# A change to a kernel

A Trainium2 kernel in raw Bass. Each change is traced through the code before it is run; then its result is given, and at the end why.

## The inputs

The reference program's inputs, by name, type and shape:

~~~text
x: float32 [32, 128, 128]
ctx_1024: float32 [32, 128, 128]
mask_1x1xSxS2_ik0: int32 [1, 1, 128, 128]
L0_attn_Wq: float32 [128, 128]
L0_attn_bq: float32 [128]
L0_attn_Wk: float32 [32, 128]
L0_attn_bk: float32 [32]
L0_attn_Wv: float32 [32, 128]
L0_attn_bv: float32 [32]
L0_attn_Wo: float32 [128, 128]
L0_attn_bo: float32 [128]
L0_xattn_w_q: float32 [128, 128]
L0_xattn_b_q: float32 [128]
L0_xattn_w_k: float32 [128, 128]
L0_xattn_b_k: float32 [128]
L0_xattn_w_v: float32 [128, 128]
L0_xattn_b_v: float32 [128]
L0_xattn_w_o: float32 [128, 128]
L0_xattn_b_o: float32 [128]
L0_ffn_sg_w: float32 [256, 128]
L0_ffn_su_w: float32 [256, 128]
L0_ffn_sd_w: float32 [128, 256]
L0_ffn_router_w: float32 [8, 128]
L0_ffn_routing_bias: float32 [8]
L0_ffn_wg: float32 [8, 256, 128]
L0_ffn_wu: float32 [8, 256, 128]
L0_ffn_wd: float32 [8, 128, 256]
L1_attn_Wq: float32 [1024, 128]
L1_attn_Wk: float32 [1024, 128]
L1_attn_Wv: float32 [1024, 128]
L1_attn_Wo: float32 [128, 1024]
L1_attn_rel_bias: float32 [32, 16]
L1_xattn_Wq: float32 [128, 128]
L1_xattn_bq: float32 [128]
L1_xattn_Wk: float32 [128, 128]
L1_xattn_bk: float32 [128]
L1_xattn_Wv: float32 [128, 128]
L1_xattn_bv: float32 [128]
L1_xattn_Wo: float32 [128, 128]
L1_xattn_bo: float32 [128]
L1_ffn_router_w: float32 [128, 8]
L1_ffn_w1: float32 [8, 128, 128]
L1_ffn_w2: float32 [8, 128, 128]
L1_ffn_shared_gate_up: float32 [128, 256]
L1_ffn_shared_down: float32 [128, 128]
L1_ffn_shared_gate_w: float32 [128, 1]
~~~

## The kernel

This version passes the check below. Parts that the changes do not touch are left out, as marked.

~~~python
from contextlib import ExitStack
from dataclasses import dataclass
from typing import Callable
import numpy as np
import concourse.bass as bass
from concourse import mybir
ALU = mybir.AluOpType
ACT = mybir.ActivationFunctionType
AX = mybir.AxisListType
F32 = mybir.dt.float32
F32R = mybir.dt.float32r
BF16 = mybir.dt.bfloat16
I32 = mybir.dt.int32
B, S, D = 32, 128, 128
H, HD = 16, 8
G = 2
NG = B // G
GT = G * S
RING = 4
PAIRS = 2
HU = H // PAIRS // 2
PARTS = 3
WINDOWS = ((0, PARTS), (1, PARTS), (2, PARTS))
ROWS = sum(hi - lo for lo, hi in WINDOWS) * HD
HALVES = 2
HH = H // HALVES
BASE = 64
TILE, SLOT = 32, 16
SHIFT = 2
FA, SA, LA, MA, VA = 5, 4, 3, 3, 3
EPS = 1e-5
class At:
    STEPS = G * RING
    def __init__(self, reg, k):
        self.reg, self.k = reg, k
    def batch(self, mul, add=0):
        if self.reg is None:
            return self.k * mul + add
        return self.reg * (self.STEPS * mul) + (self.k * mul + add)
    def group(self, mul, add=0):
        if self.reg is None:
            return (self.k // G) * mul + add
        return self.reg * (self.STEPS // G * mul) + ((self.k // G) * mul + add)
    def turn(self, mul, add=0, ahead=0):
        k = (self.k + ahead) // self.STEPS + add
        return mul * k if self.reg is None else self.reg * mul + mul * k
    def pair(self, mul, ahead=0, add=0):
        k = (self.k // G + ahead) // 2 + add
        return mul * k if self.reg is None else self.reg * (self.STEPS // G // 2 * mul) + mul * k
    def has(self, lo, hi):
        return self.reg is not None or lo <= self.k <= hi
def need(engine, semaphore, value):
    if isinstance(value, int) and value <= 0:
        return
    engine.wait_ge(semaphore, value)
def apart(engine, t, turns):
    if t.reg is not None:
        engine.sem_inc(turns, 1)
# ... lines 59 to 102 left out
def joined_steps(engine, lead, lead_emit, emit, first, loops, last, handed=None, ask=0):
# ... lines 104 to 125 left out
        self.lead = None
    def steps(self):
        return range(self.lead.first, self.lead.begun)
class Prepare:
    LATE = 2
    PIECES = 4
    def __init__(self, splits=(), folds=(), by_rel=None):
        self.splits, self.folds, self.by_rel = splits, folds, by_rel
    def cuts(self, n):
        at = [n * i // self.PIECES for i in range(self.PIECES + 1)]
# ... lines 136 to 146 left out
    def load(self, engine, step, of_steps, pieces, loaded):
        each = -(-len(pieces) // of_steps)
        for staging, source in pieces[step * each:(step + 1) * each]:
            engine.dma_start(staging, source).then_inc(loaded, 16)
# ... lines 151 to 154 left out
    def load_bias(self, sp, by_rel_stored, bias_loaded):
        _, by_rel_dram, bias = self.by_rel
        sp.wait_ge(by_rel_stored, 16)
        for h in range(KVH):
            sp.dma_start(bias[:, h % 2, h // 2, :], bass.AP(by_rel_dram, h * S * RELS + S - 1, [[RELS - 1, S], [1, S]])).then_inc(bias_loaded, 16)
        sp.wait_ge(bias_loaded, 16 * KVH)
    def take_hi(self, nc, act, i, early_loaded, late_loaded, hi_made):
# ... lines 162 to 166 left out
        nc.scalar.copy(hi, whole).then_inc(hi_made, 1)
    def take_lo(self, nc, pool, i, hi_made, lo_made):
        whole, hi, lo = self.split_pieces()[i]
        pool.wait_ge(hi_made, i + 1)
        nc.gpsimd.tensor_tensor(lo, whole, hi.bitcast(F32), ALU.subtract).then_inc(lo_made, 1)
# ... lines 172 to 182 left out
class Norm:
    SLOTS = 8
    def __init__(self, nc, ctx):
        def sb(label, shape):
            return ctx.enter_context(nc.sbuf_tensor(label, shape, F32))
# ... lines 188 to 199 left out
    def aggregate(self, nc, slot):
        return nc.vector.bn_aggr(self.moments[:, slot, :], self.stats[:, slot, :])
    def finish(self, nc, pool, slot, batch, n, var_ready, count, finished, step=None, moments=None, var_eps=None):
# ... lines 203 to 214 left out
    def take_stats(self, nc, x_sb, slot, batch):
        return nc.vector.bn_stats(self.stats[:, slot, :], row(x_sb, batch))
def row(x_sb, batch):
    return x_sb[:, bass.ds(batch, 1), :].rearrange("s a d -> s (a d)")
class Opening:
    PIECES = (0, 4, 8, 16, 24, 32)
    def __init__(self, nc, sem, ctx, a, x_sb, norm, ident, identb, by_rel):
        def sb(label, shape, dt=F32):
            return ctx.enter_context(nc.sbuf_tensor(f"load_{label}", shape, dt))
        self.a, self.x_sb, self.norm, self.ident, self.identb, self.by_rel = a, x_sb, norm, ident, identb, by_rel
# ... lines 225 to 230 left out
        self.ident_step, self.stats_taken, self.moments_ready = sem("ident_step"), sem("stats_taken"), sem("moments_ready")
        self.var_ready, self.rstd_ready = sem("var_ready"), sem("rstd_ready")
# ... lines 233 to 239 left out
    def load_x(self, sp, i):
        these = self.batches(i)
        part = slice(these.start, these.stop)
        sp.dma_start(self.x_sb[:, part, :], self.a["x"][part].rearrange("b s d -> s b d")).then_inc(self.x_loaded[i], 16)
# ... lines 244 to 246 left out
    def place_ones(self, engine, QK):
        engine.wait_ge(self.ones_ready, 1)
        for p in range(RING):
            for half in range(HALVES):
                at = half * BASE + ROWS
                engine.dma_start(QK[p][at:at + SHIFT, 1], self.ones[:]).then_inc(self.ones_placed, 16)
    def make_ident(self, nc, pool):
# ... lines 254 to 259 left out
        nc.gpsimd.tensor_copy(self.identb[:], ident[:]).then_inc(ident_step, 1)
        pool.wait_ge(ident_step, 3)
    def finish(self, nc, pool, i):
        these = self.batches(i)
        pool.wait_ge(self.moments_ready, i + 1)
        self.norm.finish(nc, pool, these.start, these.start, len(these), self.var_ready, i + 1, self.rstd_ready, None, self.moments, self.var_eps)
    def take_stats(self, nc, dve, i):
        dve.wait_ge(self.x_loaded[i], 16)
        for b in self.batches(i):
            last = nc.vector.bn_stats(self.stats[:, b, :], row(self.x_sb, b))
        last.then_inc(self.stats_taken, 1)
        dve.wait_ge(self.stats_taken, i + 1)
        for b in self.batches(i):
            last = nc.vector.bn_aggr(self.moments[:, b, :], self.stats[:, b, :])
        last.then_inc(self.moments_ready, 1)
# ... lines 275 to 284 left out
    def keep_table(self, nc, act, ps_rel):
        act.wait_ge(self.rel_made, 1)
        nc.scalar.copy(self.by_rel[:], ps_rel).then_inc(self.rel_ready, 1)
def head_attention(nc, sem, name, x_sb, norm, ident, identb, QK, layers, mask, scale, prepare, opening, make_lead, staging, make_follow, handed):
    with ExitStack() as ctx:
        tiles = ExitStack()
        def sb(label, shape, dt=F32):
            return tiles.enter_context(nc.sbuf_tensor(f"{name}_{label}", shape, dt))
        def psum(label, shape, dt=F32):
            return tiles.enter_context(nc.psum_tensor(f"{name}_{label}", shape, dt))
        ps_max = psum("ps_max", [S, 2, HU * S])
        ps_xv = psum("ps_xv", [D, 2, GT])
        ps_exp = psum("ps_exp", [S, 2, HU * S])
        ps_qk = psum("ps_qk", [D, 2, GT])
        ps_pv = psum("ps_pv", [S, 512])
        ps_out = psum("ps_out", [S, 4, 128])
        lead = None if make_lead is None else make_lead(tiles, ps_max, ps_exp, ps_pv, ps_out, ps_xv, ps_qk)
        NL = len(layers)
        NB_ALL, NG_ALL = NL * B, NL * NG
        kv_src = [source for _, source in layers]
        wq, wk, wv, wo = ([sb(f"w{c}{i}", [D, D]) for i in range(NL)] for c in "qkvo")
        bq, bk, bv = ([sb(f"b{c}{i}", [D, 1]) for i in range(NL)] for c in "qkv")
        bo = [sb(f"bo{i}", [S, D]) for i in range(NL)]
        xn = sb("xn", [S, G, D])
        xnT = [sb(f"xnT{p}", [D, GT]) for p in range(RING)]
        kvT = [sb(f"kvT{p}", [D, GT]) for p in range(RING)]
        qk_full = sb("qk_full", [D, 2, GT])
# ... lines 312 to 319 stand in the diff
        oT_spread = sb("oT_spread", [D, 2, S])
        o_tok = sb("o_tok", [S, H, HD])
        oT = sb("oT", [D, S])
        qk_dram = [nc.dram_tensor(f"{name}_qk_parts{p}", (2, PARTS, D, GT), BF16) for p in range(RING)]
        ps_shiftT = ps_qk[0:SHIFT * H, 0, 0:S // 2].bitcast(BF16)
        o_spread = ps_pv[:, 0:2 * S].rearrange("q (h d) -> q h d", d=SLOT)
        masked = mask is not None
# ... lines 327 to 335 left out
        turns_sp, turns_pool, turns_dve = sem("turns_sp"), sem("turns_pool"), sem("turns_dve")
        loaded, qk_loaded = [sem(f"loaded{i}") for i in range(NL)], [sem(f"qk_loaded{i}") for i in range(NL)]
        mask_step = sem("mask_step")
        moments_ready, var_ready, rstd_ready = sem("moments_ready"), sem("var_ready"), sem("rstd_ready")
        v_zeroed, v_filled = sem("v_zeroed"), sem("v_filled")
        prep_early, prep_late, prep_folds = sem("prep_early"), sem("prep_late"), sem("prep_folds")
        prep_hi, prep_lo, prep_fold = sem("prep_hi"), sem("prep_lo"), sem("prep_fold")
        by_rel_stored, bias_loaded = sem("by_rel_stored"), sem("bias_loaded")
        xn_ready = sem("xn_ready")
# ... lines 345 to 350 stand in the diff
        v_ready = sem("v_ready")
        split_step = sem("split_step")
        qk_stored = [sem.keep(f"qk_stored{p}") for p in range(2)]
# ... lines 354 to 360 stand in the diff
        shift_placed = [sem(f"shift_placed{p}") for p in range(2)]
        exp_scored = sem("exp_scored")
        exp_done = sem("exp_done")
        pv_done = sem("pv_done")
        spread_ready = sem("spread_ready")
        spread_turned = sem("spread_turned")
        recip_ready = sem("recip_ready")
        o_ready = sem("o_ready")
        oT_made = sem("oT_made")
        oT_ready = sem("oT_ready")
        y_made = sem("y_made")
        x_biased = sem("x_biased")
        x_done = sem("x_done")
        stats_taken = sem("stats_taken")
        LOADS = 4 + 3 * masked
        N_SPLIT = 4 + masked
        SPLITS = N_SPLIT + 4
        FIRST, LAST = -2 * FA - 1, NB_ALL + 2
# ... lines 379 to 382 left out
        LATE_SPLIT, FOLDS = (NB_ALL - 11, NB_ALL - 7) if NL > 1 else (WORK + 10, NB_ALL - 12)
        CLEAR = NB_ALL - CLEARS + 1
        FRONTS = {NB_ALL - 4: (-1,), NB_ALL - 3: (0, 1), NB_ALL - 2: (2, 3), NB_ALL - 1: (4,), NB_ALL: (5,), NB_ALL + 2: (6,)}
        OPEN_POOL, OPEN_DVE = {1 - 2 * FA: 3, 3 - 2 * FA: 4}, {FIRST: 2, FIRST + 1: 3, FIRST + 2: 4}
        SPLIT_PIECES = prepare.n_early()
        def normed(engine, group):
            engine.wait_ge(rstd_ready, norm.SLOTS // G + NG_ALL - NG + (group + 1) * MG // G)
        def over(engine):
            engine.wait_ge(x_done, NB_ALL)
# ... lines 392 to 394 left out
        def slot(t, ahead=0):
            return (t.k // G + ahead) % RING
        def layer_of(t, group):
            return min((t.k // G + group) // NG, NL - 1)
        def layer_at(t, batch):
            return min((t.k + batch) // B, NL - 1)
        def kv_of(t, group):
            return xnT if kv_src[layer_of(t, group)] is None else kvT
        def rows_of(half, n):
# ... lines 404 to 409 stand in the diff
            w = layers[i][0]
            for dst, src in ((wq, w["q"]), (wk, w["k"]), (bq, w["bq"]), (bk, w["bk"])):
                engine.dma_start(dst[i][:], src).then_inc(qk_loaded[i], 16)
        def load_vo_weights(engine, i):
            w = layers[i][0]
            for dst, src in ((wv, w["v"]), (wo, w["o"]), (bv, w["bv"]), (bo, w["bo"])):
                engine.dma_start(dst[i][:], src).then_inc(loaded[i], 16)
        def sp_program(sp):
            if kv_src[0] is not None:
                sp.dma_start(kvT[0][:], kv_src[0][:, 0:GT]).then_inc(kv_loaded[0], 16)
            if opening is not None:
                for i in range(len(Opening.PIECES) - 1):
                    opening.load_x(sp, i)
                opening.place_ones(sp, QK)
# ... lines 424 to 428 left out
            if masked:
                sp.dma_start(mask_in[:, 0, :], mask[0]).then_inc(loaded[0], 16)
                for r in range(2):
                    sp.dma_start(mask_in[r * BASE:(r + 1) * BASE, 1, :], mask[1][(1 - r) * BASE:(2 - r) * BASE, :]).then_inc(loaded[0], 16)
# ... lines 433 to 435 left out
            def emit(t):
                if t.has(-2 * LA, 2 * NG_ALL - 1 - 2 * LA):
                    p, half = slot(t, LA), t.k % 2
                    if half == 0:
                        if opening is not None and t.k == -2 * LA:
                            sp.wait_ge(opening.ones_placed, 16 * HALVES * RING)
                        sp.wait_ge(qk_stored[p % 2], t.pair(16, LA, 1))
                        apart(sp, t, turns_sp)
                        need(sp, exp_scored, t.batch(PAIRS))
                        apart(sp, t, turns_sp)
                    row = 0
                    for lo, hi in WINDOWS:
                        n = (hi - lo) * HD
                        source = bass.AP(qk_dram[p], half * HH * GT, [[H * GT, n], [(PARTS + lo) * D * GT, 2], [1, HH * GT]])
                        sp.dma_start(QK[p][half * BASE + row:half * BASE + row + n].rearrange("r c h t -> r c (h t)"), source).then_inc(qk_placed[p], 16)
                        row += n
                if t.has(1 - MA, NB_ALL - MA):
                    p, j = (t.k + MA - 1) // G % RING, (t.k + MA - 1) % G
# ... lines 454 to 462 stand in the diff
                    need(sp, v_made, t.group(1, FA + 2 - RING))
                    apart(sp, t, turns_sp)
                    need(sp, qk_made, t.group(1, FA + 2 - RING))
                    apart(sp, t, turns_sp)
                    sp.dma_start(kvT[p][:], kv_src[to][:, bass.ds(t.group(GT, (FA + 1 - to * NG) * GT), GT)]).then_inc(kv_loaded[p], 16)
                if t.reg is None and prepare.splits and t.k in LATE_LOAD:
# ... lines 469 to 475 left out
                if t.reg is None and t.k == NB_ALL - 2 and follow.sp_tables is not None:
# ... lines 477 to 479 left out
        def pool_program(pool):
            pool.sem_inc(rstd_ready, norm.SLOTS // G)
# ... lines 482 to 493 left out
            def split(t):
# ... lines 495 to 498 left out
                for c in range(2):
                    pool.wait_ge(qk_ready, t.group(2, FA * 2 + c + 1))
# ... lines 501 to 503 left out
                    def did(ins):
                        nonlocal a
                        a += 1
                        ins.then_inc(split_step, 1)
                        pool.wait_ge(split_step, t.group(SPLITS, FA * SPLITS + a))
# ... lines 509 to 521 left out
            def emit(t):
                even = t.k % 2 == 0
                if masked and t.reg is None and t.k == FIRST:
                    pool.wait_ge(mask_step, 8)
                if not even and t.has(1 - 2 * FA, 2 * NG_ALL - 1 - 2 * FA):
                    split(t)
                    of = layer_of(t, FA)
                    if t.k == 2 * (of * NG - FA) + 1:
                        pool.wait_ge(loaded[of], 16 * LOADS)
                    pool.wait_ge(xn_ready, t.group(1, FA + 1))
                    xg = x_sb[:, bass.ds(t.group(G, (FA - of * NG) * G), G), :]
                    nc.gpsimd.tensor_tensor(xg, xg, bo[of][:].unsqueeze(1).to_broadcast([S, G, D]), ALU.add).then_inc(x_biased, 1)
                if opening is not None and t.reg is None and t.k in OPEN_POOL:
                    opening.finish(nc, pool, OPEN_POOL[t.k])
                if even and t.has(4, NB_ALL + 2):
                    pool.wait_ge(moments_ready, t.group(1, -1))
# ... lines 538 to 553 left out
        def dve_program(dve):
# ... lines 555 to 559 left out
            def read_masks():
                nc.vector.memset(ones[:], 1.0).then_inc(mask_step, 1)
                dve.wait_ge(loaded[0], 16 * LOADS)
# ... lines 563 to 574 left out
            def normalise(t):
                need(dve, xnT_made, t.group(1, FA + 1))
                if layer_of(t, FA + 1) > 0:
                    dve.wait_ge(rstd_ready, t.group(1, FA + 2 - NG + norm.SLOTS // G))
                    apart(dve, t, turns_dve)
                elif lead is not None and t.reg is None and t.k <= 1:
                    dve.wait_ge(lead.rstd_ready, norm.SLOTS // G + (NG if t.k == 1 else t.k // G + FA + 2))
                elif opening is not None and t.reg is None and t.k < LOOPS[0][0]:
                    dve.wait_ge(opening.rstd_ready, 1 + opening.piece_of(min(t.k - FIRST + 1, B - 1) if t.k < LOOPS[0][0] - 2 else B - 1))
                for j in range(G):
                    last = norm.normalise(nc, xn[:, j, :], x_sb, t.group(G, (FA + 1 - layer_of(t, FA + 1) * NG) * G + j))
                last.then_inc(xn_ready, 1)
            def maxima(t, v):
# ... lines 588 to 636 stand in the diff
                    if t.k == NB_ALL - 1:
                        follow.dve_logits(dve)
                    if t.k == NB_ALL:
                        follow.dve_choose(dve)
                    if t.k == NB_ALL + 1:
                        follow.dve_combine(dve)
            def lead_emit(t):
# ... lines 644 to 648 left out
        def act_program(act):
# ... lines 650 to 652 left out
            def exponents(t, v):
                act.wait_ge(exp_scored, t.batch(PAIRS, v + 1))
                need(act, pv_done, t.batch(PAIRS, -PAIRS + v + 1))
                nc.scalar.activation(E[:, :, heads_of(v), :], ps_exp[:].rearrange("k a (h q) -> k a h q", h=HU), ACT.Exp,
                                     scale=scale).then_inc(exp_done, 1)
            def emit(t):
                now, nxt, prev = t.has(0, NB_ALL - 1), t.has(1 - MA, NB_ALL - MA), t.has(1, NB_ALL)
# ... lines 660 to 674 stand in the diff
                    act.wait_ge(xnT_made, t.group(1, FA + 1))
                    need(act, qk_made, t.group(1, FA + 1 - RING))
                    need(act, v_made, t.group(1, FA + 1 - RING))
# ... lines 678 to 703 stand in the diff
                    act.wait_ge(opening.rel_ready, 1)
                    prepare.spread_bias(act, by_rel_stored)
                if t.reg is None and WORK <= t.k < WORK + 16 and prepare.folds:
                    prepare.load(act, t.k - WORK, 16, prepare.sources(prepare.folds), prep_folds)
                if opening is not None and t.reg is None and t.k == FIRST + 7:
                    opening.keep_table(nc, act, ps_pv[:, 0:RELS])
                if t.reg is None and prepare.splits:
# ... lines 711 to 714 left out
                if t.reg is None:
                    if t.k == NB_ALL - 3:
# ... lines 717 to 723 left out
            follow.act(act)
        def pe_program(pe):
            if opening is not None:
                pe.wait_ge(opening.ident_step, 3)
            def count_masks():
                pe.wait_ge(mask_step, 3)
                nc.tensor.matmul(ps_xv[:, 0, 0:S], ones[:], keep[:, 1, :], start=True, stop=True).then_inc(mask_step, 1)
# ... lines 731 to 737 stand in the diff
                if t.k == 0:
                    pe.wait_ge(lead.pT_ready, B)
                    pe.wait_ge(lead.v_ready, NG)
                    pe.wait_ge(lead.o_ready, B)
                if t.k == 1:
                    pe.wait_ge(lead.x_done, B)
            def scores(t, v):
                with_max, with_exp = t.has(-MA, NB_ALL - MA - 1), t.has(0, NB_ALL - 1)
                q_of, e_of = (t.k + MA) // G % RING, slot(t)
                max_of, exp_of = (slice(j * S, (j + 1) * S) for j in ((t.k + MA) % G, t.k % G))
                if with_max:
                    if v == 0:
                        pe.wait_ge(qk_placed[q_of], t.turn(96, 1, MA))
                    need(pe, max_taken, t.batch(PAIRS, MA * PAIRS + v))
                if with_exp:
                    if v == 0:
                        pe.wait_ge(shift_placed[t.k % 2], t.group(32, 32))
                    need(pe, exp_done, t.batch(PAIRS, v))
                for half in range(HALVES):
                    for r in range(2):
                        here, there = slice(r * BASE, (r + 1) * BASE), slice((1 - r) * BASE, (2 - r) * BASE)
                        if masked and with_max:
                            nc.tensor.matmul(ps_max[here, half, :].rearrange("q (h k) -> q h k", h=HU), identb[here, here],
                                             drop_q[here].unsqueeze(1).to_broadcast([BASE, HU, S]), start=True, stop=False, skip_group_check=True)
                        if masked and with_exp:
                            nc.tensor.matmul(ps_exp[there, 1 - half, :].rearrange("k (h q) -> k h q", h=HU), identb[here, here],
                                             drop_k[here].unsqueeze(1).to_broadcast([BASE, HU, S]), start=True, stop=False, skip_group_check=True)
                for half in range(HALVES):
                    for i in range(HU):
# ... lines 767 to 771 left out
                        if with_exp:
                            rows = rows_of(1 - half, ROWS + SHIFT)
                            last_exp = nc.tensor.matmul(ps_exp[:, 1 - half, i * S:(i + 1) * S], QK[e_of][rows, 1, h, exp_of], QK[e_of][rows, 0, h, exp_of],
# ... lines 775 to 779 left out
            def values(t, v, back):
                p, j = (t.k - back) // G % RING, (t.k - back) % G
                if v == 0:
                    pe.wait_ge(v_ready, t.group(1, 1))
                    need(pe, o_ready, t.batch(1, -back))
                pe.wait_ge(exp_done, t.batch(PAIRS, v + 1 - PAIRS * back))
                for half in range(HALVES):
                    for i in range(HU):
                        h = v * HU + i
                        window = (half * HH + h) * TILE + half * SLOT
                        last = nc.tensor.matmul(ps_pv[TILE * i:TILE * (i + 1), v * S:(v + 1) * S], V[p][:, j, window:window + TILE], E[:, half, h, :],
                                                start=half == 0, stop=half == 1, skip_group_check=True)
                last.then_inc(pv_done, 1)
            def transpose_x(t):
                pe.wait_ge(xn_ready, t.group(1, FA + 1))
                need(pe, v_ready, t.group(1, VA))
# ... lines 796 to 818 stand in the diff
                last.then_inc(v_made, 1)
# ... lines 820 to 836 stand in the diff
                need(pe, x_done, t.batch(1, -2))
                nc.tensor.matmul(ps_out[:, 1, :], oT[:], wo[layer_at(t, -2)][:], start=True, stop=True).then_inc(y_made, 1)
            def emit(t):
                even = t.k % 2 == 0
                now, nxt, prev = t.has(0, NB_ALL - 1), t.has(1 - MA, NB_ALL - MA), t.has(1, NB_ALL)
                front = even and t.has(-2 * FA, 2 * NG_ALL - 2 - 2 * FA)
                if lead is not None and t.reg is None:
                    take_banks(t)
                if masked and t.reg is None and t.k == FIRST:
                    count_masks()
                if masked and t.reg is None and t.k == FIRST + 1:
                    pe.wait_ge(mask_step, 8)
                scores(t, 0)
                if prev:
                    values(t, 1, 1)
# ... lines 852 to 871 stand in the diff
                    if t.k == NB_ALL - 3:
                        pe.wait_ge(max_taken, PAIRS * NB_ALL)
                        pe.wait_ge(v_ready, NG_ALL)
                    for j in FRONTS.get(t.k, ()):
                        follow.pe_front(pe, Turn(None, j))
            def lead_emit(t):
                if t.reg is None and t.k == lead.join + 2:
                    pe.wait_ge(xnT_ready, 1)
# ... lines 880 to 883 left out
KVH, WD = 4, 64
FEAT = KVH * WD
REP = H // KVH
# ... lines 887 to 908 left out
def shared_heads(nc, sem, name, x_sb, norm, ident, folded, bias, ctx, bank_scores, bank_pT_v, bank_o, bank_xy, bank_k, bank_q):
    def sb(label, shape, dt=F32, side="left"):
        return ctx.enter_context(nc.sbuf_tensor(f"{name}_{label}", shape, dt, side=side))
    wq, wk, wv, wo = folded
    xn = sb("xn", [S, G, D], side="right")
    xnT = [sb(f"xnT{p}", [D, GT], side="right") for p in range(RING)]
# ... lines 915 to 918 left out
    neg_max = [sb(f"neg_max{p}", [S, KVH]) for p in range(2)]
# ... lines 920 to 924 left out
    oT = sb("oT", [128, 2, S])
# ... lines 926 to 931 left out
    moments_ready, var_ready, rstd_ready, turns_pool = sem("moments_ready"), sem("var_ready"), sem("rstd_ready"), sem("turns_pool")
    xn_ready, xT_made, xT_ready = sem("xn_ready"), sem("xT_made"), sem("xT_ready")
    qk_made, qk_ready, v_made, v_ready = sem("qk_made"), sem("qk_ready"), sem("v_made"), sem("v_ready")
# ... lines 935 to 937 left out
    pv_done, o_ready, y_made, x_done = sem("pv_done"), sem("o_ready"), sem("y_made"), sem("x_done")
    stats_taken, turns_dve = sem("stats_taken"), sem("turns_dve")
    FG, AHEAD, BEGUN = 3, 3, 16
# ... lines 941 to 943 left out
    def pool_step(t):
        pool = nc.gpsimd
        if t.reg is None and t.k == FIRST:
            pool.sem_inc(rstd_ready, norm.SLOTS // G)
        if t.k % 2 == 1 and t.has(3, B + 1):
            pool.wait_ge(moments_ready, t.group(1, 0))
# ... lines 950 to 957 left out
    def dve_step(t):
        even = t.k % 2 == 0
# ... lines 960 to 965 left out
        if t.has(1, B):
            dve.wait_ge(y_made, t.batch(1, 0))
            xb = row(x_sb, t.batch(1, -1))
            nc.vector.tensor_tensor(xb, ps_xy[:, GT:GT + D], xb, ALU.add).then_inc(x_done, 1)
        if t.has(-AHEAD, B - 1 - AHEAD):
# ... lines 971 to 973 left out
            nc.vector.tensor_tensor(scores[p][:], ps_scores[:, :, 0:2 * S].rearrange("q r (j k) -> q r j k", j=2), bias[:], ALU.add).then_inc(biased, 1)
            dve.wait_ge(biased, t.batch(1, AHEAD + 1))
            nc.vector.tensor_reduce(neg_max[p][:], scores[p][:].rearrange("q r j k -> q (r j) k"), AX.X, ALU.max, negate=True).then_inc(max_ready, 1)
        if t.has(0, B - 1):
            dve.wait_ge(pv_done, t.batch(1, 1))
            need(dve, y_made, t.batch(1, 0))
            nc.vector.tensor_copy(oT[:], ps_o[:, 0:2, :]).then_inc(o_ready, 1)
        if not even and t.has(-2 * FG - 1, 2 * NG - 2 * FG - 3):
            normalise(t)
        if t.has(1, B):
            dve.wait_ge(x_done, t.batch(1, 0))
            apart(dve, t, turns_dve)
            norm.take_stats(nc, x_sb, (t.k - 1) % norm.SLOTS, t.batch(1, -1)).then_inc(stats_taken, 1)
        if even and t.has(2, B):
            dve.wait_ge(stats_taken, t.batch(1, 0))
            apart(dve, t, turns_dve)
            dve.wait_ge(rstd_ready, t.group(1, 0))
# ... lines 991 to 993 left out
            last.then_inc(moments_ready, 1)
    act = nc.scalar
    def act_step(t):
        now = t.has(0, B - 1)
        front = t.k % 2 == 0 and t.has(-2 * FG, 2 * NG - 2 - 2 * FG)
        if now:
            act.wait_ge(pT_made, t.batch(1, 1))
            need(act, pv_done, t.batch(1, 0))
            nc.scalar.copy(probsT[:], ps_pT[:]).then_inc(pT_ready, 1)
        if front:
# ... lines 1004 to 1006 left out
            nc.scalar.copy(xnT[par(t, 2 * FG)][:], ps_xy[:, 0:GT]).then_inc(xT_ready, 1)
# ... lines 1008 to 1013 left out
        if front:
            for i, (dst, src) in enumerate(((Q, ps_q), (K, ps_k))):
# ... lines 1016 to 1018 left out
                nc.scalar.copy(dst[par(t, 2 * FG)][:], src[:]).then_inc(qk_ready, 1)
        if t.k % 2 == 1 and t.has(-1, 2 * NG - 3):
            act.wait_ge(v_made, t.group(1, 2))
            need(act, pv_done, t.batch(1, -1))
            nc.scalar.copy(V[par(t, 1)][:], ps_v[:]).then_inc(v_ready, 1)
    pe = nc.tensor
    def pe_step(t):
        even = t.k % 2 == 0
        now = t.has(0, B - 1)
        front = even and t.has(-2 * FG, 2 * NG - 2 - 2 * FG)
# ... lines 1029 to 1034 left out
        if t.has(1, B):
            pe.wait_ge(o_ready, t.batch(1, 0))
# ... lines 1037 to 1039 left out
            last.then_inc(y_made, 1)
        if t.has(-AHEAD, B - 1 - AHEAD):
            p, b = par(t, AHEAD), (t.k + AHEAD) % G
            pe.wait_ge(qk_ready, t.group(2, 2 * ((t.k % G + AHEAD) // G) + 2))
# ... lines 1044 to 1056 left out
        if now:
# ... lines 1058 to 1065 left out
            last.then_inc(pv_done, 1)
# ... lines 1067 to 1079 left out
    def act_early(front, part):
        if part == 0:
            act.wait_ge(xT_made, front + 1)
            nc.scalar.copy(xnT[front][:], ps_k[:, 0, :]).then_inc(xT_ready, 1)
        else:
            act.wait_ge(qk_made, 2 * front + part)
            nc.scalar.copy((Q, K)[part - 1][front][:], ps_k[:]).then_inc(qk_ready, 1)
    def pe_early(front, part):
        if part == 0:
            pe.wait_ge(xn_ready, front + 1)
# ... lines 1090 to 1093 left out
        else:
            if part == 1:
                pe.wait_ge(xT_ready, front + 1)
            else:
                pe.wait_ge(qk_ready, 2 * front + 1)
# ... lines 1099 to 1103 left out
NMG = B // MG
MT = MG * S
EXP = 8
SLOTS = 16
# ... lines 1108 to 1113 left out
    def uses(self, mul, add=0):
# ... lines 1115 to 1143 left out
def experts(nc, sem, name, x_sb, norm, ident, QK, w, small, matrices, layer, out, ctx, normed, over):
# ... lines 1145 to 1153 left out
    def sb(label, shape, dt=F32, stack=ctx):
        return stack.enter_context(nc.sbuf_tensor(f"{name}_{label}", shape, dt))
# ... lines 1156 to 1173 left out
    xnT = [spare[1][:, p] for p in range(2)]
# ... lines 1175 to 1179 left out
    xn_ready, xT_made, xnT_ready, xh_ready = sem("xn_ready"), sem("xT_made"), sem("xnT_ready"), sem("xh_ready")
# ... lines 1181 to 1183 left out
    def psum(label, shape):
        return ctx.enter_context(nc.psum_tensor(f"{name}_{label}", shape, F32))
# ... lines 1186 to 1203 left out
    stats_taken, moments_ready = sem("stats_taken"), sem("moments_ready")
    var_ready, rstd_ready = sem("var_ready"), sem("rstd_ready")
    turns_dve, turns_pool = sem("turns_dve"), sem("turns_pool")
# ... lines 1207 to 1226 left out
    def buffer(t, c, group=0):
        return ((t.k + group) * C + c) % HB
    def gate_of(t, c, group=0):
# ... lines 1230 to 1232 left out
    def wait_lo(engine, t, c, group=0):
# ... lines 1234 to 1241 left out
    def sp_rest(sp):
# ... lines 1243 to 1250 left out
        def emit(t):
# ... lines 1252 to 1261 left out
            if is_last and t.has(1, NMG):
# ... lines 1263 to 1265 left out
                sp.dma_start(out[these].rearrange("b s d -> s b d"), x_sb[:, these, :]).then_inc(x_stored, 16)
# ... lines 1267 to 1380 left out
    def dve_rest(dve):
# ... lines 1382 to 1397 left out
        def make_hidden(t, c):
            row, up = chunks[c]
# ... lines 1400 to 1421 left out
        def take_lo(t, c, group=0):
# ... lines 1423 to 1427 left out
        def emit(t):
            now, prev = t.has(0, NMG - 1), t.has(1, NMG)
# ... lines 1430 to 1481 left out
    def act_rest(act):
# ... lines 1483 to 1489 left out
        def take_hi(t, c, group=0):
# ... lines 1491 to 1500 left out
        def emit(t):
            now, prev = t.has(0, NMG - 1), t.has(1, NMG)
# ... lines 1503 to 1538 left out
    def pe_rest(pe):
# ... lines 1540 to 1566 left out
        def emit(t):
            now, prev = t.has(0, NMG - 1), t.has(1, NMG)
# ... lines 1569 to 1606 left out
HALF_B = B // 2
# ... lines 1608 to 1611 left out
def sparse_experts(nc, sem, name, x_sb, norm, ident, QK, w, small, matrices, ctx, normed, over, blank, ahead):
    def sb(label, shape, dt=F32, stack=ctx):
        return stack.enter_context(nc.sbuf_tensor(f"{name}_{label}", shape, dt))
    def psum(label, shape):
        return ctx.enter_context(nc.psum_tensor(f"{name}_{label}", shape, F32))
# ... lines 1617 to 1619 left out
    xnT = [sb(f"xnT{p}", [D, MT]) for p in range(2)]
# ... lines 1621 to 1628 left out
    before, ones = sb("before", [S, S], BF16), sb("ones", [S, S], BF16)
# ... lines 1630 to 1639 left out
    slot = sb("slot", [S, 2, HALF_B])
# ... lines 1641 to 1667 left out
    xn_ready, xT_made, xnT_ready, xh_ready, xl_ready = sem("xn_ready"), sem("xT_made"), sem("xnT_ready"), sem("xh_ready"), sem("xl_ready")
# ... lines 1669 to 1676 left out
    loaded = [sem.keep(f"gathered{choice}") for choice in range(2)]
    weights_ready, weighed = sem("weights_ready"), sem("weighed")
    mixed, stats_taken, moments_ready, var_ready, rstd_ready = sem("mixed"), sem("stats_taken"), sem("moments_ready"), sem("var_ready"), sem("rstd_ready")
# ... lines 1680 to 1708 left out
    def half(h, n):
# ... lines 1710 to 1874 left out
    def dve_rest(dve):
# ... lines 1876 to 1890 left out
        def take_out(u):
            dve.wait_ge(last_done, u + 1)
            high, low = ps_y[u % 2][:, 0:D], ps_y[u % 2][:, D:2 * D]
# ... lines 1894 to 2024 left out
    def pe_rest(pe):
        over(pe)
        expert = {}
        def first_products(u):
            if routed(u):
# ... lines 2030 to 2033 left out
                high, low = (m[:, bass.ds(expert[u] * 4, 4), :].rearrange("d a f -> d (a f)") for m in (gate_up_hi, gate_up_lo))
                pe.wait_ge(rl_ready, n + 1)
                x_hi, x_lo = rh[n % 3][:], rl[n % 3][:]
            else:
                high, low = (m[:, 0:4, :].rearrange("d a f -> d (a f)") for m in (gate_up_hi, gate_up_lo))
# ... lines 2039 to 2052 left out
        def last_products(u):
# ... lines 2054 to 2058 left out
            for c in range(2):
                at = bass.ds(expert[u] * 2 + c, 1) if routed(u) else slice(c, c + 1)
# ... lines 2061 to 2107 left out
def decoder(nc, a, out):
    scale = HD ** -0.5
    with ExitStack() as ctx:
        def sb(stack, label, shape, dt=F32):
            return stack.enter_context(nc.sbuf_tensor(label, shape, dt))
        x_sb = sb(ctx, "x_sb", [S, B, D])
        norm = Norm(nc, ctx)
        ident, identb = sb(ctx, "ident", [D, D]), sb(ctx, "identb", [D, D], BF16)
        bias = sb(ctx, "bias", [S, 2, 2, S])
        QK = [sb(ctx, f"QK{p}", [D, 2, HH, GT], BF16) for p in range(RING)]
        sems, first_sems, ahead = Semaphores(nc), Semaphores(nc), Ahead()
# ... lines 2119 to 2132 left out
        def splits(staging, layer, made):
            whole = [sb(staging, f"experts{layer}_whole{i}", [128, len(CHUNKS[layer]), 128]) for i in range(Prepare.LATE)]
            if layer == 0:
                gate_up_hi, gate_up_lo, down = made
                n = (EXP + 1) * 2
                first, second = slice(0, n), slice(n, 2 * n)
# ... lines 2139 to 2154 left out
        with ExitStack() as shared:
            folded = [sb(shared, f"shared1_{c}", [D, FEAT]) for c in "qkvo"]
            with ExitStack() as first:
                made = matrices(first, 0)
                small = router_tiles(first, 0)
                with ExitStack() as staging:
                    by_rel = sb(staging, "by_rel", [D, RELS])
                    by_rel_dram = nc.dram_tensor("by_rel_dram", (KVH, S, RELS), F32)
# ... lines 2163 to 2229 left out
def layout(i):
# ... lines 2231 to 2243 left out
    def padded(*columns):
        m = np.zeros((columns[0].shape[0], SLOTS), np.float32)
        at = 0
# ... lines 2247 to 2288 left out
~~~

## The check

Each version is built for the chip and then run in the instruction-level simulator with its race detector on. The run must end, and the outputs must be finite and agree with the reference within bounds. A version can fail by a data race, a semaphore race, a deadlock, NaN or inf, wrong values, a read of memory that it has not written, or a refusal by the build. The simulator fills memory that was never written with NaN and refuses most reads of bytes that still belong to an earlier tile.

## Change 1, to the kernel above

~~~diff
--- before.py
+++ after.py
@@ -312,8 +312,7 @@
         rest = sb("rest", [D, GT])
         parts = [sb(f"parts{p}", [D, 2, PARTS, GT], BF16) for p in range(2)]
         V = [sb(f"V{p}", [S, G, H * TILE + SLOT]) for p in range(RING)]
-        neg_max = sb("neg_max", [S, HALVES, HH])
-        shift = sb("shift", [S, HALVES, SHIFT, HH], BF16)
+        neg_max = [sb(f"neg_max{p}", [S, HALVES, HH]) for p in range(2)]
         shiftT = [sb(f"shiftT{p}", [SHIFT * H, S], BF16) for p in range(2)]
         E = sb("E", [S, HALVES, HH, S])
         recip = sb("recip", [S, H])
@@ -345,6 +344,7 @@
         xnT_made = sem("xnT_made")
         xnT_ready = sem("xnT_ready")
         kv_loaded = [sem(f"kv_loaded{p}") for p in range(RING)]
+        q_made = sem("q_made")
         qk_made = sem("qk_made")
         qk_ready = sem("qk_ready")
         v_made = sem("v_made")
@@ -354,7 +354,6 @@
         qk_placed = [sem(f"qk_placed{p}") for p in range(RING)]
         max_scored = sem("max_scored")
         max_taken = sem("max_taken")
-        shift_hi = sem("shift_hi")
         shift_ready = sem("shift_ready")
         shiftT_made = sem("shiftT_made")
         shiftT_ready = sem("shiftT_ready")
@@ -404,6 +403,8 @@
             return slice(half * BASE, half * BASE + n)
         def heads_of(v):
             return slice(v * HU, (v + 1) * HU)
+        def shift_of(t, ahead):
+            return neg_max[(t.k + ahead) % 2][:].rearrange("q a h -> q (a h)").bitcast(BF16).rearrange("q (a h i) -> q a h i", a=HALVES, i=SHIFT)
         def v_heads(tile):
             return tile[:, :, SLOT:SLOT + H * TILE].rearrange("s j (h d) -> s j h d", d=TILE)
         def load_qk_weights(engine, i):
@@ -454,9 +455,9 @@
                     turned = shiftT[(t.k + MA - 1) % 2]
                     sp.wait_ge(shiftT_ready, t.batch(1, MA))
                     apart(sp, t, turns_sp)
-                    for half in range(HALVES):
-                        at = half * BASE + ROWS
-                        sp.dma_start(QK[p][at:at + SHIFT, 0, :, j * S:j * S + S], turned[half * SHIFT * HH:(half + 1) * SHIFT * HH, :]).then_inc(shift_placed[(t.k + MA - 1) % 2], 16)
+                    for i in range(SHIFT):
+                        at = ROWS + i
+                        sp.dma_start(QK[p][at:at + BASE + 1:BASE, 0, :, j * S:j * S + S], turned[i:SHIFT * H:SHIFT, :]).then_inc(shift_placed[(t.k + MA - 1) % 2], 16)
                 to = layer_of(t, FA + 1)
                 if kv_src[to] is not None and t.k % 2 == 0 and t.has(-2 * FA, 2 * NG_ALL - 4 - 2 * FA):
                     p = slot(t, FA + 1)
@@ -588,49 +589,48 @@
                 if t.has(-MA, NB_ALL - MA - 1):
                     dve.wait_ge(max_scored, t.batch(PAIRS, MA * PAIRS + v + 1))
                     if v == 0:
-                        need(dve, shift_ready, t.batch(1, MA))
-                    nc.vector.tensor_reduce(neg_max[:, :, heads_of(v)], ps_max[:].rearrange("q a (h k) -> q a h k", h=HU),
+                        need(dve, shiftT_made, t.batch(1, MA - 1))
+                    nc.vector.tensor_reduce(neg_max[(t.k + MA) % 2][:, :, heads_of(v)], ps_max[:].rearrange("q a (h k) -> q a h k", h=HU),
                                             AX.X, ALU.max, negate=True).then_inc(max_taken, 1)
             def emit(t):
                 odd = t.k % 2 == 1
                 if masked and t.reg is None and t.k == FIRST:
                     make_drops()
                 maxima(t, 0)
-                if t.has(2, NB_ALL + 1):
-                    dve.wait_ge(y_made, t.batch(1, -1))
-                    dve.wait_ge(x_biased, t.group(1, 0))
-                    xb = row(x_sb, t.batch(1, -2 - layer_at(t, -2) * B))
-                    nc.vector.tensor_tensor(xb, ps_out[:, 1, :], xb, ALU.add).then_inc(x_done, 1)
-                    dve.wait_ge(x_done, t.batch(1, -1))
+                if t.has(3, NB_ALL + 2):
+                    dve.wait_ge(x_done, t.batch(1, -2))
                     apart(dve, t, turns_dve)
-                    norm.take_stats(nc, x_sb, (t.k - 2) % norm.SLOTS, t.batch(1, -2 - layer_at(t, -2) * B)).then_inc(stats_taken, 1)
+                    norm.take_stats(nc, x_sb, (t.k - 3) % norm.SLOTS, t.batch(1, -3 - layer_at(t, -3) * B)).then_inc(stats_taken, 1)
                 if odd and t.has(-2 * FA - 1, 2 * NG_ALL - 2 * FA - 3):
                     normalise(t)
+                if not odd and t.has(4, NB_ALL + 2):
+                    dve.wait_ge(stats_taken, t.batch(1, -2))
+                    apart(dve, t, turns_dve)
+                    dve.wait_ge(rstd_ready, t.group(1, -1))
+                    apart(dve, t, turns_dve)
+                    for j in range(G):
+                        last = norm.aggregate(nc, (t.k - 4 + j) % norm.SLOTS)
+                    last.then_inc(moments_ready, 1)
+                maxima(t, 1)
+                if t.has(-MA, NB_ALL - MA - 1):
+                    dve.wait_ge(max_taken, t.batch(PAIRS, (MA + 1) * PAIRS))
+                    low, high = (shift_of(t, MA)[:, :, :, i] for i in range(SHIFT))
+                    nc.vector.tensor_tensor(low, neg_max[(t.k + MA) % 2][:], high, ALU.subtract).then_inc(shift_ready, 1)
                 if t.has(1, NB_ALL):
                     dve.wait_ge(spread_turned, t.batch(1, 0))
                     nc.vector.reciprocal(recip[:], o_spread[:, :, HD]).then_inc(recip_ready, 1)
                     dve.wait_ge(recip_ready, t.batch(1, 0))
                     need(dve, oT_made, t.batch(1, -1))
                     nc.vector.tensor_tensor(o_tok[:], o_spread[:, :, 0:HD], recip[:].unsqueeze(2).to_broadcast([S, H, HD]), ALU.mult).then_inc(o_ready, 1)
-                maxima(t, 1)
-                if t.has(-MA, NB_ALL - MA - 1):
-                    dve.wait_ge(max_taken, t.batch(PAIRS, (MA + 1) * PAIRS))
-                    need(dve, shiftT_made, t.batch(1, MA))
-                    nc.vector.tensor_copy(shift[:, :, 0, :], neg_max[:]).then_inc(shift_hi, 1)
-                    dve.wait_ge(shift_hi, t.batch(1, MA + 1))
-                    nc.vector.tensor_tensor(shift[:, :, 1, :], neg_max[:], shift[:, :, 0, :], ALU.subtract).then_inc(shift_ready, 1)
+                if t.has(2, NB_ALL + 1):
+                    dve.wait_ge(y_made, t.batch(1, -1))
+                    dve.wait_ge(x_biased, t.group(1, 0))
+                    xb = row(x_sb, t.batch(1, -2 - layer_at(t, -2) * B))
+                    nc.vector.tensor_tensor(xb, ps_out[:, 1, :], xb, ALU.add).then_inc(x_done, 1)
                 if opening is not None and t.reg is None and t.k in OPEN_DVE:
                     opening.take_stats(nc, dve, OPEN_DVE[t.k])
                 if opening is not None and t.reg is None and t.k == FIRST + 4:
                     opening.fold_table(nc, dve)
-                if odd and t.has(3, NB_ALL + 1):
-                    dve.wait_ge(stats_taken, t.batch(1, -1))
-                    apart(dve, t, turns_dve)
-                    dve.wait_ge(rstd_ready, t.group(1, 0))
-                    apart(dve, t, turns_dve)
-                    for j in range(G):
-                        last = norm.aggregate(nc, (t.k - 3 + j) % norm.SLOTS)
-                    last.then_inc(moments_ready, 1)
                 if t.reg is None:
                     for j in FRONTS.get(t.k, ()):
                         follow.dve_front(dve, Turn(None, j))
@@ -660,15 +660,22 @@
                 front = t.k % 2 == 0 and t.has(-2 * FA, 2 * NG_ALL - 2 - 2 * FA)
                 if now:
                     exponents(t, 0)
-                if prev:
-                    act.wait_ge(pv_done, t.batch(PAIRS, 0))
-                    need(act, spread_turned, t.batch(1, -1))
-                    nc.scalar.copy(oT_spread[:].rearrange("d u q -> d (u q)"), ps_pv[:, 0:2 * S]).then_inc(spread_ready, 1)
                 if nxt:
                     q = (t.k + MA - 1) % 2
                     act.wait_ge(shiftT_made, t.batch(1, MA))
                     need(act, shift_placed[q], t.group(32, 32))
                     nc.scalar.copy(shiftT[q][:], ps_shiftT).then_inc(shiftT_ready, 1)
+                if prev:
+                    act.wait_ge(pv_done, t.batch(PAIRS, 0))
+                    need(act, spread_turned, t.batch(1, -1))
+                    nc.scalar.copy(oT_spread[:].rearrange("d u q -> d (u q)"), ps_pv[:, 0:2 * S]).then_inc(spread_ready, 1)
+                if t.has(2, NB_ALL + 1):
+                    of = layer_at(t, -2)
+                    if t.k == of * B + 2:
+                        act.wait_ge(loaded[of], 16 * LOADS)
+                    act.wait_ge(oT_made, t.batch(1, -1))
+                    need(act, y_made, t.batch(1, -2))
+                    nc.scalar.activation(oT[:], ps_out[:, 0, :], ACT.Identity, bias=bv[of][:, 0:1]).then_inc(oT_ready, 1)
                 if t.reg is None and t.k == NB_ALL:
                     follow.act_route(act)
                 if front:
@@ -678,26 +685,22 @@
                     nc.scalar.copy(xnT[slot(t, FA)][:], ps_xv[:, 0, :]).then_inc(xnT_ready, 1)
                 if now:
                     exponents(t, 1)
+                if front:
+                    if t.k == 2 * (layer_of(t, FA) * NG - FA):
+                        act.wait_ge(qk_loaded[layer_of(t, FA)], 64)
+                    act.wait_ge(q_made, t.group(1, FA + 1))
+                    need(act, split_step, t.group(SPLITS, (FA - 1) * SPLITS + N_SPLIT))
+                    nc.scalar.activation(qk_full[:, 0, :], ps_qk[:, 0, :], ACT.Identity, bias=bq[layer_of(t, FA)][:, 0:1]).then_inc(qk_ready, 1)
                 if t.k % 2 == 1 and t.has(1 - 2 * FA, 2 * NG_ALL - 1 - 2 * FA):
-                    if t.k == 1 + 2 * (layer_of(t, FA) * NG - FA):
-                        act.wait_ge(qk_loaded[layer_of(t, FA)], 64)
                     act.wait_ge(qk_made, t.group(1, FA + 1))
                     need(act, split_step, t.group(SPLITS, FA * SPLITS))
-                    nc.scalar.activation(qk_full[:, 0, :], ps_qk[:, 0, :], ACT.Identity, bias=bq[layer_of(t, FA)][:, 0:1]).then_inc(qk_ready, 1)
                     nc.scalar.activation(qk_full[:, 1, :], ps_qk[:, 1, :], ACT.Identity, bias=bk[layer_of(t, FA)][:, 0:1]).then_inc(qk_ready, 1)
-                if t.k % 2 == 0 and t.has(-2 * VA, 2 * NG_ALL - 2 - 2 * VA):
-                    if t.k == -2 * VA:
+                if t.k % 2 == 1 and t.has(1 - 2 * VA, 2 * NG_ALL - 1 - 2 * VA):
+                    if t.k == 1 - 2 * VA:
                         act.wait_ge(v_filled, RING)
                     act.wait_ge(v_made, t.group(1, VA + 1))
-                    need(act, pv_done, t.batch(PAIRS, 0))
+                    need(act, pv_done, t.group(PAIRS * G, 0))
                     nc.scalar.copy(v_heads(V[slot(t, VA)])[:, :, :, 0:HD], ps_xv[:, 1, :].rearrange("s (j h d) -> s j h d", j=G, d=HD)).then_inc(v_ready, 1)
-                if prev:
-                    of = layer_at(t, -1)
-                    if t.k == of * B + 1:
-                        act.wait_ge(loaded[of], 16 * LOADS)
-                    act.wait_ge(oT_made, t.batch(1, 0))
-                    need(act, y_made, t.batch(1, -1))
-                    nc.scalar.activation(oT[:], ps_out[:, 0, :], ACT.Identity, bias=bv[of][:, 0:1]).then_inc(oT_ready, 1)
                 if lead is None and t.reg is None and BULK[0] <= t.k < BULK[1]:
                     prepare.load(act, t.k - BULK[0], BULK[1] - BULK[0], prepare.early(), prep_early)
                 if opening is not None and t.reg is None and t.k == LAST - 8:
@@ -731,7 +734,7 @@
             def take_banks(t):
                 if t.k == FIRST:
                     pe.wait_ge(lead.qk_ready, 2 * NG - 2)
-                if t.k == 1 - 2 * FA:
+                if t.k == -2 * FA:
                     pe.wait_ge(lead.qk_ready, 2 * NG)
                 if t.k == -MA:
                     pe.wait_ge(lead.biased, B)
@@ -796,23 +799,28 @@
                 for j in range(G):
                     last = nc.tensor.transpose(ps_xv[:, 0, j * S:(j + 1) * S], xn[:, j, :], ident[:])
                 last.then_inc(xnT_made, 1)
-            def project_qk(t):
+            def project_q(t):
                 p, of = slot(t, FA), layer_of(t, FA)
-                if t.k == 2 * (of * NG - FA) + 1:
+                if t.k == 2 * (of * NG - FA):
                     pe.wait_ge(qk_loaded[of], 64)
                 pe.wait_ge(xnT_ready, t.group(1, FA + 1))
-                if kv_src[of] is not None:
-                    pe.wait_ge(kv_loaded[p], t.turn(16, 1 - of * NG // RING, 2 * FA))
                 need(pe, qk_ready, t.group(2, 2 * FA))
                 if t.has(1 - MA, NB_ALL - MA):
                     pe.wait_ge(shiftT_ready, t.batch(1, MA))
-                nc.tensor.matmul(ps_qk[:, 0, :], wq[of][:], xnT[p][:], start=True, stop=True)
+                nc.tensor.matmul(ps_qk[:, 0, :], wq[of][:], xnT[p][:], start=True, stop=True).then_inc(q_made, 1)
+            def project_k(t):
+                p, of = slot(t, FA), layer_of(t, FA)
+                if kv_src[of] is not None:
+                    pe.wait_ge(kv_loaded[p], t.turn(16, 1 - of * NG // RING, 2 * FA))
+                pe.wait_ge(qk_ready, t.group(2, 2 * FA + 1))
+                if t.has(1 - MA, NB_ALL - MA):
+                    pe.wait_ge(shiftT_ready, t.batch(1, MA))
                 nc.tensor.matmul(ps_qk[:, 1, :], wk[of][:], kv_of(t, FA)[p][:], start=True, stop=True).then_inc(qk_made, 1)
             def project_v(t):
                 p, of = slot(t, VA), layer_of(t, VA)
-                if t.k == 2 * (of * NG - VA):
+                if t.k == 2 * (of * NG - VA) + 1:
                     pe.wait_ge(loaded[of], 16 * LOADS)
-                pe.wait_ge(xnT_ready, t.group(1, FA + 1) if t.has(-2 * FA, 2 * NG_ALL - 2 * FA - 2) else NG_ALL)
+                pe.wait_ge(xnT_ready, t.group(1, FA + 1) if t.has(1 - 2 * FA, 2 * NG_ALL - 2 * FA - 1) else NG_ALL)
                 need(pe, v_ready, t.group(1, VA))
                 for j in range(G):
                     last = nc.tensor.matmul(ps_xv[:, 1, j * D:(j + 1) * D], kv_of(t, VA)[p][:, j * S:(j + 1) * S], wv[of][:], start=True, stop=True)
@@ -820,17 +828,17 @@
             def turn_shift(t):
                 pe.wait_ge(shift_ready, t.batch(1, MA))
                 need(pe, shiftT_ready, t.batch(1, MA - 1))
-                qk = t.group(2, 2 * FA)
+                qk = t.group(2, 2 * FA + t.k % 2)
                 need(pe, qk_ready, min(2 * NG_ALL, qk) if t.reg is None else qk)
-                nc.tensor.transpose(ps_shiftT, shift[:].rearrange("q a i h -> q (a i h)"), identb[:]).then_inc(shiftT_made, 1)
+                nc.tensor.transpose(ps_shiftT, shift_of(t, MA - 1).rearrange("q a h i -> q (a h i)"), identb[:]).then_inc(shiftT_made, 1)
             def turn_spread(t):
                 pe.wait_ge(spread_ready, t.batch(1, 0))
                 for i in range(2):
                     last = nc.tensor.transpose(ps_pv[:, i * S:(i + 1) * S], oT_spread[:, i, :], ident[:])
                 last.then_inc(spread_turned, 1)
             def turn_o(t):
-                pe.wait_ge(o_ready, t.batch(1, 0))
-                need(pe, x_done, t.batch(1, -1))
+                pe.wait_ge(o_ready, t.batch(1, -1))
+                need(pe, x_done, t.batch(1, -2))
                 nc.tensor.transpose(ps_out[:, 0, :], o_tok[:].rearrange("s h d -> s (h d)"), ident[:]).then_inc(oT_made, 1)
             def output(t):
                 pe.wait_ge(oT_ready, t.batch(1, -1))
@@ -852,20 +860,22 @@
                 if nxt:
                     turn_shift(t)
                 if t.has(2, NB_ALL + 1):
-                    output(t)
+                    turn_o(t)
                 if front:
                     transpose_x(t)
+                if not even and t.has(1 - 2 * VA, 2 * NG_ALL - 1 - 2 * VA):
+                    project_v(t)
                 scores(t, 1)
                 if prev:
                     turn_spread(t)
+                if t.has(2, NB_ALL + 1):
+                    output(t)
+                if front:
+                    project_q(t)
                 if not even and t.has(1 - 2 * FA, 2 * NG_ALL - 1 - 2 * FA):
-                    project_qk(t)
-                if even and t.has(-2 * VA, 2 * NG_ALL - 2 - 2 * VA):
-                    project_v(t)
+                    project_k(t)
                 if now:
                     values(t, 0, 0)
-                if prev:
-                    turn_o(t)
                 if opening is not None and t.reg is None and t.k == FIRST + 6:
                     opening.multiply_table(nc, pe, ps_pv[:, 0:RELS])
                 if t.reg is None:
~~~

### Trace

1. The hunks, in the diff's order.
- `neg_max` becomes two fp32 tiles and `shift` goes.
- `q_made` is added and `shift_hi` dropped.
- `shift_of` views a `neg_max` tile as bf16 pairs.
- The SP shift DMAs split by `i` instead of by half.
- DVE: `maxima` waits on `shiftT_made`, one in-place subtract makes the low part, `take_stats` and `aggregate` move later, and the reciprocal and residual add move down.
- ACT: the `oT` copy moves to step k for batch k-2, the q bias to even steps, the v copy to odd steps.
- PE: `take_banks` moves its `2 * NG` wait from `1 - 2 * FA` to `-2 * FA`. `project_qk` splits in two, `project_v` moves to odd steps and `turn_o` to batch k-2. `turn_shift` gets a new `qk_ready` target.

2. Space: `neg_max` grows by one 64 B tile per partition, and `shift` frees 64 B. No growth worth summing.

3. Does the bf16 view hold the right numbers? [S,16] fp32 becomes [S,32] bf16, split as a=2, h=8, i=2. With the low half first, i=1 is the truncated top half. `nc.vector.tensor_tensor(low, neg_max[...], high, ALU.subtract)` writes, for each element, the low half of the word it reads. An fp32 input rules out the packed 16-bit mode, and `tensor_tensor` has no two-port mode by the Trainium skill's VectorE page, so the elements ascend. It waits for `max_taken` at 2k+8, which covers both reduces. The residual is finite, and the transpose reads the tile after `shift_ready`. The values hold.

4. Reuse of `neg_max`: at step k batch b=k+3 writes slot b%2. `need(dve, shiftT_made, t.batch(1, MA - 1))` asks for k+2=b-1, so batch b-2 has been transposed. At k=-3 the target is -1 and is skipped. At k=-1 it is 1, met by `turn_shift` at PE step -2. Closed.

5. Shift DMA: transposed rows are half*16+h*2+i. `turned[i:32:2]` gives 16 rows in (half,h) order. The destination partitions are 48+i and 112+i (ROWS is 24+16+8=48), eight heads each. Both sides have 2048 elements in the same order, and only the leading dim steps partitions. Two DMAs still add 32. Row 48 now holds the low part and row 49 the high; the ones rows face both, so the sum is unchanged.

6. Bank `ps_qk` is one bank: 2*256*4=2048 B. Do q, k and the shift transposes collide? At k=2m, `turn_shift` wants `qk_ready` 2m+10, so every group before m+5 has been read. `project_q` then waits for `shiftT_ready` k+3. At k=2m+1, `turn_shift` wants 2m+11, so the new q has been read. `project_k` waits for the same 2m+11 and for the shift copy. Steady state is ordered, and the `min(2 * NG_ALL, qk)` bounds the tail.

7. `ps_out` and `o_tok`: at step k=5 `turn_o` waits for `o_ready` 4 and `x_done` 3. ACT then waits for `oT_made` 4, `output` for `oT_ready` 4, and DVE adds after `y_made` 4. DVE rewrites `o_tok` only after `oT_made` 4, issued earlier in the PE step. `values(t,0,0)` wants `o_ready` 5, which DVE makes after `turn_spread`, issued ahead of `values`. No cycle.

8. V path: at k=2m+1 group m+3 refills the slot of m-1; `t.group(PAIRS * G, 0)`=4m covers batches through 2m-1. The next `transpose_x` waits for `v_ready` 4+m, given by step 2m+1. Closed. For statistics, at k=4 `aggregate` needs `stats_taken` 2, from steps 3 and 4, and pool wants `moments_ready` 1 at k=4. Closed.

9. Entry with a lead. `take_banks` runs at the top of PE `emit`, before `scores`, `transpose_x` and `project_q`. Now `if t.k == -2 * FA: pe.wait_ge(lead.qk_ready, 2 * NG)` holds main step -10 until `lead.qk_ready` reaches 32. Who supplies 31 and 32? ACT's copies after the lead's q/k projections for group 15. The lead's `front` is even k up to 2*NG-2-2*FG=24, so group 15 is projected at lead step 24 and group 14 at lead step 22.

10. Is lead step 24 issued on PE before main step -10? PE's `lead_emit` says `if t.reg is None and t.k == lead.join + 2: pe.wait_ge(xnT_ready, 1)`. `xnT_ready` 1 is the main layer's first ACT copy of `ps_xv`, and it needs `transpose_x` of main step -10, the first `front`. So lead step join+2 must come after main step -10 in the PE stream, or the old code could never have run.

11. Which lead step is join+2? The old waits give 30 at FIRST=-11 and 32 at -9, two steps apart, as one group per two lead steps would. The order lead 22, main -11, lead 23, main -10, lead 24, main -9 satisfies all three waits with join=22. The `xnT_ready` guard also has a purpose only if the lead still projects into the borrowed bank afterwards. The main layer transposes through `ps_xv` at -10, and group 15 then reuses it. Had group 15 been issued before -10, waiting for 30 rather than 32 ahead of that transpose would leave the borrowed bank unprotected. `joined_steps` and the definition of `join` are left out, so the placement is inferred from these lines.

12. Following it: PE stops at the start of main step -10 with `lead.qk_ready` at 30. Counts 31 and 32 need matmuls of lead step 24, later in the same PE stream. No other engine projects them. `lead.qk_ready` is incremented only by ACT copies that wait for those matmuls. PE waits on work queued behind itself, and all engines then drain into waits.

13. Does the rest of the start rescue this? The new `project_q` at -10 does need the lead's q bank free, which explains the moved wait, but the lead's step order is untouched by the diff.

14. Weighing: values, bank order and buffer reuse in steady state hold by steps 3 to 8. The entry wait is independent of timing, so if lead step 24 follows main step -10 it hangs on every schedule. The doubt is only the unprinted interleaving. The forecast is a deadlock at the handover from the lead.

Verdict before the run: it deadlocks (chance of passing: 17 in 100).

### Result

The version deadlocked.

~~~text
DeadlockException: Deadlock detected!
simulate(): machine quiescent with 13 timeline(s) still parked — deadlock:
  Core 0: ACT waits for PE, PE waits for ACT.
  The program has branches, so an instruction said to be still to come may never run.
  Core 0: ACT is stuck at I-12520 (TensorCopy, kernel.py:685): cross1_xnT_made (Sem118) is 0 and must be >= 1. PE I-23287 (Matmult, kernel.py:800) would add 1, but comes 2 instructions after I-23285, where PE is stuck; 15 more instructions would add to it.
  Core 0: PE is stuck at I-23285 (EventSemaphore, just before kernel.py:800): shared1_qk_ready (Sem235) is 30 and must be >= 32. ACT I-12539 (TensorCopy, kernel.py:1029) would add 1, b
~~~

## Trying a fix

Step 12 found it: PE I-23285 is `take_banks`' wait at `-2 * FA`, with shared1_qk_ready 30 of 32; ACT I-12520 awaits cross1_xnT_made 1 from I-23287 behind that wait, and shared1's copy I-12539 follows ACT I-12520. The message is cut there.

~~~diff
--- before.py
+++ after.py
@@ -406,4 +406,8 @@
         def shift_of(t, ahead):
             return neg_max[(t.k + ahead) % 2][:].rearrange("q a h -> q (a h)").bitcast(BF16).rearrange("q (a h i) -> q a h i", a=HALVES, i=SHIFT)
+        def q_turn(t, front):
+            if lead is None or t.reg is not None or t.k > 1 - 2 * FA:
+                return front
+            return t.k == 1 - 2 * FA
         def v_heads(tile):
             return tile[:, :, SLOT:SLOT + H * TILE].rearrange("s j (h d) -> s j h d", d=TILE)
@@ -686,6 +690,6 @@
                 if now:
                     exponents(t, 1)
-                if front:
-                    if t.k == 2 * (layer_of(t, FA) * NG - FA):
+                if q_turn(t, front):
+                    if t.k // 2 == layer_of(t, FA) * NG - FA:
                         act.wait_ge(qk_loaded[layer_of(t, FA)], 64)
                     act.wait_ge(q_made, t.group(1, FA + 1))
@@ -735,5 +739,5 @@
                 if t.k == FIRST:
                     pe.wait_ge(lead.qk_ready, 2 * NG - 2)
-                if t.k == -2 * FA:
+                if t.k == 1 - 2 * FA:
                     pe.wait_ge(lead.qk_ready, 2 * NG)
                 if t.k == -MA:
@@ -802,5 +806,5 @@
             def project_q(t):
                 p, of = slot(t, FA), layer_of(t, FA)
-                if t.k == 2 * (of * NG - FA):
+                if t.k // 2 == of * NG - FA:
                     pe.wait_ge(qk_loaded[of], 64)
                 pe.wait_ge(xnT_ready, t.group(1, FA + 1))
@@ -871,5 +875,5 @@
                 if t.has(2, NB_ALL + 1):
                     output(t)
-                if front:
+                if q_turn(t, front):
                     project_q(t)
                 if not even and t.has(1 - 2 * FA, 2 * NG_ALL - 1 - 2 * FA):
~~~

With a lead, only the first q projection and its ACT copy move to step -9, behind the wait for 32. Both steps have `k // G` = -5, so `q_made` 1 and `qk_ready` 1 and 2 keep their order, and the weight waits still fire. PE then waits inside -9 for ACT's q copy, which is safe if both engines likely interleave the lead alike. The hidden tail, where `follow` takes banks, could still hold a second fault. Chance of passing: 77 in 100.

The patched version passed the check.

The pass confirms the handover: the wait for 32 at step -9, with the first group's q projection and copy behind it, no longer closes the cycle. The patch cures the fault and was not run on a chip. It gives up the even-step q projection for that one group where a lead exists. The five hunks ran together, so none is proven alone. That both engines interleave the lead alike was a guess at left-out lines.

## Why change 1 failed

The rule comes from the code and the message: a wait must not stand, in its engine's program, ahead of an instruction that the increment it lacks depends on, by whatever path of waits and program order. Before the change the wait stood at step -9, behind the first `transpose_x` and ahead of both projections, so it also guarded `ps_qk`, which the lead likely still uses.

A chip would hang too (not run): the Trainium skill's page on debugging hangs names unsatisfiable semaphore waits as a cause of hangs.

The trace in hindsight. Steps 9 to 12 decided it. Step 11's order (join=22, lead step 24 after main -10) rested on left-out lines; the count 30 and the pending increment agree with it, but the message does not print `join`. Step 12 closed the cycle through PE's own later matmuls; the message shows another one, through ACT's program order. Both follow from the same early wait. The doubt in step 14 about the interleaving is settled as to the deadlock. The worry in step 13 over the q bank is why the patched version moves the first q projection along with the wait.

To carry over. When a wait moves earlier in an engine's program, check which instructions now stand behind it and whether the missing increment depends on one of them, directly or through a wait that another engine must pass first.
